# A change to a kernel

A Trainium2 kernel in Tile. Each change is traced through the code before it is run; then its result is given, and at the end why.

## The inputs

The reference program's inputs, by name, type and shape:

~~~text
x: float32 [8, 128, 64, 64]
L0_conv_off_w: float32 [27, 128, 3, 3]
L0_conv_off_b: float32 [27]
L0_conv_w: float32 [128, 128, 3, 3]
L0_conv_b: float32 [128]
L0_conv_gamma: float32 [128]
L0_conv_beta: float32 [128]
L1_conv_gate_w: float32 [4, 128]
L1_conv_gate_b: float32 [4]
L1_conv_gate_bias: float32 [4]
L1_conv_expert_w: float32 [4, 128, 128, 3, 3]
L1_conv_expert_b: float32 [4, 128]
L1_conv_shared_w: float32 [128, 128, 3, 3]
L1_conv_shared_b: float32 [128]
~~~

## The kernel

This version passes the check below. Parts that the changes do not touch are left out, as marked.

~~~python
from contextlib import ExitStack
import concourse.bass as bass
import concourse.tile as tile
from concourse import mybir
from concourse._compat import with_exitstack
from concourse.masks import make_identity
F32 = mybir.dt.float32
I32 = mybir.dt.int32
AF = mybir.ActivationFunctionType
ALU = mybir.AluOpType
AX = mybir.AxisListType
PSUM = bass.MemoryType.PSUM
DRAM = bass.MemoryType.DRAM
P = 128
H = W = 64
HW = H * W
HP = WP = H + 2
TAPS = 9
NT = HW // P
CH = 512
NCH = HW // CH
TPC = CH // P
TH = NT // 2
NQ = HP * WP // P
TQ = 4
MARGIN = WP + 1
NE = 4
TOPK = 2
GN_EPS = 1e-5
BN_EPS = 1e-5
REACH = 2
NR = 2 * REACH + 1
PR, PC = 8, 16
NRB, NCB = H // PR, W // PC
WR, WC = PR + 2 * REACH, PC + 2 * REACH
UR, UC = WR + 2, WC + 2
# ... lines 37 to 44 stand in the diff
def deform_moe_conv(
    ctx: ExitStack,
    tc: tile.TileContext,
    x: bass.AP,
    off_w: bass.AP,
    off_b: bass.AP,
    dw: bass.AP,
    db: bass.AP,
    gamma: bass.AP,
    beta: bass.AP,
    gate_w: bass.AP,
    gate_b: bass.AP,
    gate_bias: bass.AP,
    expert_w: bass.AP,
    expert_b: bass.AP,
    shared_w: bass.AP,
    shared_b: bass.AP,
    out: bass.AP,
):
    nc = tc.nc
    B = x.shape[0]
    const = ctx.enter_context(tc.tile_pool(name="const", bufs=1))
    small = ctx.enter_context(tc.tile_pool(name="small", bufs=2))
    dram = ctx.enter_context(tc.tile_pool(name="dram", bufs=1, space=DRAM))
    ps_s = ctx.enter_context(tc.tile_pool(name="ps_s", bufs=1, space=PSUM))
    gsel = const.tile([P, 32, 4], F32, name="gsel")
    nc.gpsimd.memset(gsel, 0.25)
    nc.gpsimd.affine_select(
        out=gsel, in_=gsel, compare_op=ALU.is_ge, fill=0.0, base=0,
        pattern=[[-4, 32], [0, 4]], channel_multiplier=1,
    )
    nc.gpsimd.affine_select(
        out=gsel, in_=gsel, compare_op=ALU.is_ge, fill=0.0, base=3,
        pattern=[[4, 32], [0, 4]], channel_multiplier=-1,
    )
    gsel = gsel.rearrange("p a b -> p (a b)")
    nhalf = const.tile([P, 1], F32, name="nhalf")
    nc.gpsimd.memset(nhalf, -0.5)
    db_sb = const.tile([P, 1], F32, name="db_sb")
    gamma_sb = const.tile([P, 1], F32, name="gamma_sb")
# ... lines 85 to 92 stand in the diff
        nc.gpsimd.tensor_tensor(dst, ve, nhalf, ALU.pow)
    def group_affine(stats, scale=None, shift=None):
        mv = small.tile([P, 2], F32, name="mv")
        nc.vector.bn_aggr(mv, stats)
        pm = ps_s.tile([P, 4], F32, name="pm", tag="pss")
        nc.tensor.matmul(pm[:, 0:1], lhsT=gsel, rhs=mv[:, 0:1], start=True, stop=True)
        d = small.tile([P, 1], F32, name="d")
        nc.vector.tensor_tensor(d, mv[:, 0:1], pm[:, 0:1], ALU.subtract)
        e = small.tile([P, 1], F32, name="e")
        nc.vector.scalar_tensor_tensor(e, d, d, mv[:, 1:2], ALU.mult, ALU.add)
        pv = ps_s.tile([P, 4], F32, name="pv", tag="pss")
        nc.tensor.matmul(pv[:, 0:1], lhsT=gsel, rhs=e, start=True, stop=True)
        gm = small.tile([P, 1], F32, name="gm")
        nc.vector.tensor_tensor(gm, mv[:, 0:1], d, ALU.subtract)
        if scale is None:
            scale = small.tile([P, 1], F32, name="scale")
            shift = small.tile([P, 1], F32, name="shift")
        rsqrt(scale, pv[:, 0:1], GN_EPS)
        nc.vector.scalar_tensor_tensor(shift, gm, -1.0, scale, ALU.mult, ALU.mult)
        pooled = small.tile([P, 1], F32, name="pooled")
        nc.vector.tensor_tensor(pooled, d, scale, ALU.mult)
        return scale, shift, pooled
    def clear_border(t):
        nc.gpsimd.memset(t[:, 0, :], 0.0)
        nc.gpsimd.memset(t[:, HP - 1, :], 0.0)
        nc.gpsimd.memset(t[:, 1 : HP - 1, 0:1], 0.0)
        nc.gpsimd.memset(t[:, 1 : HP - 1, WP - 1 : WP], 0.0)
    def padded(pool, name):
        t = pool.tile([P, HP, WP], F32, name=name)
# ... lines 122 to 355 stand in the diff
                nc.scalar.copy(zs[i][:, 3 * ky * P : 3 * (ky + 1) * P], pz)
            def s_part(i, ky, py):
                t, r = patches[i]
                b, h, c = blocks[t]
                lo, hi = row_range(h * NRB // 2 + r, ky)
                s = ap4.tile([P, 3, WR, WC], F32, name="s")
                first = PR * r + REACH - ky
                nc.vector.tensor_tensor(
                    s[:, :, lo:hi, :],
# ... lines 365 to 371 stand in the diff
                    k = 3 * ky + kx
                    cl, ch = col_range(c, kx)
                    nc.tensor.matmul(
                        py[:, lo - ky + 2 : hi - ky + 2, cl - kx + 2 : ch - kx + 2],
                        lhsT=zs[i][:, k * P : (k + 1) * P],
                        rhs=s[:, kx, lo:hi, cl:ch],
                        start=(k == 0), stop=(k == TAPS - 1),
                        skip_group_check=True,
                    )
            def collect(i, py):
                t, r = patches[i]
                b, h, c = blocks[t]
# ... lines 384 to 436 stand in the diff
            a2 = st.enter_context(tc.tile_pool(name="g2", bufs=2))
            gp = st.enter_context(tc.tile_pool(name="gp", bufs=8))
            ap4 = st.enter_context(tc.tile_pool(name="ap4", bufs=4))
            gdram = st.enter_context(tc.tile_pool(name="gdram", bufs=1, space=DRAM))
            ps_o = st.enter_context(tc.tile_pool(name="ps_o", bufs=1, space=PSUM))
            ps_x = st.enter_context(tc.tile_pool(name="ps_x", bufs=1, space=PSUM))
            ps_t = st.enter_context(tc.tile_pool(name="ps_t", bufs=2, space=PSUM))
            ps_y = st.enter_context(tc.tile_pool(name="ps_y", bufs=2, space=PSUM))
            ident = a1.tile([P, P], F32, name="ident")
            make_identity(nc, ident)
            offw_sb = a1.tile([P, TAPS, 27], F32, name="offw_sb")
            nc.sync.dma_start(out=offw_sb, in_=off_w)
            pad = padded(a1, "pad")
            nc.sync.dma_start(
                out=pad[:, 1 : H + 1, 1 : W + 1], in_=x[0].rearrange("c (h w) -> c h w", w=W)
            )
            base = a1.tile([P, NT, 27], F32, name="base")
            gi = a1.tile([P, NT, 3, 3], I32, name="gi", tag="fl_i")
            bb = a1.tile([P, 27], F32, name="bb")
            nc.sync.dma_start(out=bb, in_=off_b.partition_broadcast(P))
            for half in range(2):
                rows = slice(64 * half, 64 * half + 64)
                nc.gpsimd.iota(
                    gi[rows], pattern=[[2, NT], [1, 3], [0, 3]], base=half - 1, channel_multiplier=0
                )
            nc.vector.tensor_copy(base[:, :, 0:9], gi.rearrange("p t a b -> p t (a b)"))
            gj = a1.tile([P, NT, 3, 3], I32, name="gj", tag="fl_i")
            for half in range(2):
                rows = slice(64 * half, 64 * half + 64)
                nc.gpsimd.iota(
                    gj[rows], pattern=[[0, NT], [0, 3], [1, 3]], base=-1, channel_multiplier=1
# ... lines 468 to 470 left out
            nc.vector.tensor_tensor(
                base, base, bb.unsqueeze(1).to_broadcast([P, NT, 27]), ALU.add
            )
            tables = [gdram.tile([MARGIN + HP * WP, 4 * P], F32, name=f"table{i}") for i in range(2)]
            views = [t.rearrange("r (s c) -> r s c", c=P) for t in tables]
            rest = HP * WP - NQ * P
            zeros = a1.tile([MARGIN, P], F32, name="zeros")
            nc.gpsimd.memset(zeros, 0.0)
            for v in views:
                for s in range(4):
                    nc.sync.dma_start(out=v[:MARGIN, s, :], in_=zeros)
                    r0 = MARGIN + NQ * P - s // 2 * WP - s % 2
                    end = MARGIN + HP * WP
                    nc.sync.dma_start(out=v[r0 : r0 + rest, s, :], in_=zeros[:rest])
                    if r0 + rest < end:
                        nc.sync.dma_start(out=v[r0 + rest : end, s, :], in_=zeros[: end - r0 - rest])
            dw_sb = a1.tile([P, TAPS, P], F32, name="dw_sb")
            nc.sync.dma_start(out=dw_sb, in_=dw)
            def prepare(b, made):
                inside = pad[:, 1 : H + 1, 1 : W + 1]
                if b:
                    nc.sync.dma_start(out=inside, in_=x[b].rearrange("c (h w) -> c h w", w=W))
                yield
                stats = small.tile([P, NCH, 6], F32, name="stats")
                for c in range(NCH):
                    nc.vector.bn_stats(stats[:, c, :], pad[:, 1 + 8 * c : 9 + 8 * c, 1 : W + 1])
                scale, shift, _ = group_affine(stats)
                for c in range(NCH):
                    part = pad[:, 1 + 8 * c : 9 + 8 * c, 1 : W + 1]
                    nc.scalar.activation(part, part, AF.Identity, bias=shift, scale=scale)
                yield
                wts = a2.tile([P, NT, TAPS, 4], F32, name="wts")
                idx = a2.tile([P, NT, TAPS], I32, name="idx")
                for h in range(2):
                    po = ps_o.tile([P, TH, 27], F32, name="po")
                    for c in range(TH // TPC):
                        pc = ps_o.tile([27, CH], F32, name="pc")
                        r = 8 * (h * (TH // TPC) + c)
                        for k in range(TAPS):
                            ky, kx = divmod(k, 3)
                            nc.tensor.matmul(
                                pc,
                                lhsT=offw_sb[:, k, :],
                                rhs=pad[:, r + ky : r + ky + 8, kx : kx + W],
                                start=(k == 0),
                                stop=(k == TAPS - 1),
                            )
                        oc = a2.tile([27, CH], F32, name="oc", bufs=1)
                        nc.scalar.copy(oc, pc)
# ... lines 520 to 525 left out
                    om = a1.tile([P, TH, 27], F32, name="om")
# ... lines 527 to 530 left out
                    nc.vector.tensor_scalar(pos, pos, -1.0, float(H), ALU.max, ALU.min)
                    fl_i = a1.tile([P, TH, 18], I32, name="fl_i")
                    nc.vector.tensor_copy(fl_i, pos)
                    fl = a1.tile([P, TH, 18], F32, name="fl")
                    nc.vector.tensor_copy(fl, fl_i)
                    up = a1.tile([P, TH, 18], F32, name="up")
                    nc.vector.tensor_tensor(up, fl, pos, ALU.is_gt)
                    nc.vector.tensor_tensor(fl, fl, up, ALU.subtract)
                    nc.vector.tensor_scalar(fl, fl, float(H - 1), None, ALU.min)
                    nc.vector.tensor_tensor(pos, pos, fl, ALU.subtract)
                    nc.vector.tensor_scalar(up, pos, -1.0, 1.0, ALU.mult, ALU.add)
                    lin = a1.tile([P, TH, TAPS], F32, name="lin")
                    nc.vector.scalar_tensor_tensor(
                        lin, fl[:, :, 0:9], float(WP), fl[:, :, 9:18], ALU.mult, ALU.add
                    )
                    nc.vector.tensor_scalar(idx[:, ts, :], lin, float(MARGIN + WP + 1), None, ALU.add)
                    wy = a1.tile([P, TH, 18], F32, name="wy")
                    nc.vector.tensor_tensor(wy[:, :, 0:9], up[:, :, 0:9], msk, ALU.mult)
                    nc.vector.tensor_tensor(wy[:, :, 9:18], pos[:, :, 0:9], msk, ALU.mult)
                    for s in range(4):
                        dy, dx = divmod(s, 2)
                        nc.vector.tensor_tensor(
# ... lines 553 to 555 left out
                            ALU.mult,
                        )
                made[b] = (wts, idx)
                v = views[b % 2]
                flat = pad.rearrange("p h w -> p (h w)")
                for q in range(0, NQ, TQ):
                    n = min(TQ, NQ - q)
                    tq = a2.tile([P, TQ, P], F32, name="tq")
                    for q4 in range(0, n, 4):
                        n4 = min(4, n - q4)
                        px = ps_x.tile([P, 4, P], F32, name="px")
                        for j in range(n4):
                            f = (q + q4 + j) * P
                            nc.tensor.transpose(px[:, j, :], flat[:, f : f + P], ident)
                        nc.scalar.copy(tq[:, q4 : q4 + n4, :], px[:, :n4, :])
                    for s in range(4):
                        r0 = MARGIN + q * P - s // 2 * WP - s % 2
                        nc.sync.dma_start(
                            out=v[r0 : r0 + n * P, s, :].rearrange("(j p) c -> p j c", p=P),
                            in_=tq[:, :n, :],
                        )
                    yield
            def sample(b, wts, idx, between):
                for g in range(NCH):
                    py = ps_y.tile([P, CH], F32, name="py")
                    for k in range(TAPS):
                        pt = ps_t.tile([P, TPC, P], F32, name="pt")
                        for j in range(TPC):
                            t = g * TPC + j
                            quad = gp.tile([P, 4 * P], F32, name="quad")
                            nc.gpsimd.indirect_dma_start(
                                out=quad,
                                out_offset=None,
                                in_=tables[b % 2],
                                in_offset=bass.IndirectOffsetOnAxis(ap=idx[:, t, k : k + 1], axis=0),
                            )
                            acc = ap4.tile([P, P], F32, name="acc")
                            nc.scalar.activation(
                                acc, quad[:, 0:P], AF.Copy, scale=wts[:, t, k, 0:1]
                            )
                            for s in range(1, 4):
                                nc.vector.scalar_tensor_tensor(
                                    acc, quad[:, s * P : (s + 1) * P], wts[:, t, k, s : s + 1], acc,
                                    ALU.mult, ALU.add,
                                )
                            nc.tensor.transpose(pt[:, j, :], acc, ident)
                        val = ap4.tile([P, CH], F32, name="val", bufs=2)
                        nc.scalar.copy(val, pt.rearrange("p j c -> p (j c)"))
                        nc.tensor.matmul(
                            py, lhsT=dw_sb[:, k, :], rhs=val, start=(k == 0), stop=(k == TAPS - 1)
                        )
                    y = a2.tile([P, CH], F32, name="yg")
                    nc.scalar.activation(y, py, AF.Identity, bias=db_sb)
                    nc.vector.bn_stats(ystats[:, b * NCH + g, :], y)
                    nc.sync.dma_start(out=ydram[b][:, g * CH : (g + 1) * CH], in_=y)
                    next(between, None)
                    next(between, None)
            made = {}
            for _ in prepare(0, made):
                pass
            for b in range(B):
                between = prepare(b + 1, made) if b + 1 < B else iter(())
# ... lines 618 to 629 stand in the diff
    rsqrt(yscale, ymv[:, 1:2], BN_EPS)
    nc.vector.tensor_tensor(yscale, yscale, gamma_sb, ALU.mult)
    yshift = const.tile([P, 1], F32, name="yshift")
    nc.vector.tensor_tensor(yshift, ymv[:, 0:1], yscale, ALU.mult)
    nc.vector.tensor_tensor(yshift, beta_sb, yshift, ALU.subtract)
    with ExitStack() as st:
        b1 = st.enter_context(tc.tile_pool(name="b1", bufs=1))
        b2 = st.enter_context(tc.tile_pool(name="b2", bufs=2))
        ps_c = st.enter_context(tc.tile_pool(name="ps_c", bufs=4, space=PSUM))
        gw_sb = b1.tile([P, NE], F32, name="gw_sb")
        nc.sync.dma_start(out=gw_sb, in_=gate_w)
        gb_sb = b1.tile([P, NE], F32, name="gb_sb")
        nc.sync.dma_start(out=gb_sb, in_=gate_b.partition_broadcast(P))
        gbias_sb = b1.tile([P, NE], F32, name="gbias_sb")
        nc.sync.dma_start(out=gbias_sb, in_=gate_bias.partition_broadcast(P))
        eb_sb = b1.tile([P, NE], F32, name="eb_sb")
        nc.sync.dma_start(out=eb_sb, in_=expert_b)
        sb_sb = b1.tile([P, 1], F32, name="sb_sb")
        nc.sync.dma_start(out=sb_sb, in_=shared_b)
        sw_sb = b1.tile([P, TAPS, P], F32, name="sw_sb")
        ew_sb = b1.tile([P, NE, TAPS, P], F32, name="ew_sb")
        lower = b1.tile([P, NE, NE], F32, name="lower")
        nc.gpsimd.memset(lower, 1.0)
        nc.gpsimd.affine_select(
            out=lower, in_=lower, compare_op=ALU.is_gt, fill=0.0, base=0,
            pattern=[[1, NE], [-1, NE]], channel_multiplier=0,
        )
        pad2 = padded(b1, "pad2")
        def residual(b):
            x1 = b1.tile([P, HW], F32, name="x1", bufs=3)
            stats = small.tile([P, NCH, 6], F32, name="stats")
            for c in range(NCH):
                cs = slice(c * CH, (c + 1) * CH)
                if c % 2 == 0:
                    xt = b2.tile([P, 2 * CH], F32, name="xt")
                    nc.sync.dma_start(out=xt, in_=x[b, :, c * CH : (c + 2) * CH])
                    nc.sync.dma_start(
                        out=x1[:, c * CH : (c + 2) * CH], in_=ydram[b][:, c * CH : (c + 2) * CH]
# ... lines 668 to 672 left out
                nc.scalar.activation(y, y, AF.Relu, bias=yshift, scale=yscale)
                nc.gpsimd.tensor_tensor(y, y, xt[:, c % 2 * CH : (c % 2 + 1) * CH], ALU.add)
                nc.vector.bn_stats(stats[:, c, :], y)
            scale, shift, pooled = group_affine(stats)
            pg = ps_s.tile([P, NE], F32, name="pg", tag="pss")
            nc.tensor.matmul(
                pg, lhsT=pooled.to_broadcast([P, P]), rhs=gw_sb, start=True, stop=True
            )
            score = small.tile([P, NE], F32, name="score")
            nc.vector.tensor_tensor(score, pg, gb_sb, ALU.add)
            nc.scalar.activation(score, score, AF.Sigmoid)
            biased = small.tile([P, NE], F32, name="biased")
            nc.vector.tensor_tensor(biased, score, gbias_sb, ALU.add)
            mine = biased.unsqueeze(2).to_broadcast([P, NE, NE])
            others = biased.unsqueeze(1).to_broadcast([P, NE, NE])
            ahead = small.tile([P, NE, NE], F32, name="ahead")
            nc.vector.tensor_tensor(ahead, others, mine, ALU.is_equal)
            nc.vector.tensor_tensor(ahead, ahead, lower, ALU.mult)
            more = small.tile([P, NE, NE], F32, name="more")
            nc.vector.tensor_tensor(more, others, mine, ALU.is_gt)
            nc.vector.tensor_tensor(ahead, ahead, more, ALU.add)
            rank = small.tile([P, NE], F32, name="rank")
            nc.vector.tensor_reduce(rank, ahead, AX.X, ALU.add)
            wd = small.tile([P, NE], F32, name="wd")
            nc.vector.scalar_tensor_tensor(
                wd, rank, TOPK - 0.5, score, ALU.is_lt, ALU.mult
            )
            tot = small.tile([P, 1], F32, name="tot")
            nc.vector.tensor_reduce(tot, wd, AX.X, ALU.add)
            nc.vector.reciprocal(tot, tot)
            nc.vector.tensor_scalar(wd, wd, tot, None, ALU.mult)
            wmix = b2.tile([P, TAPS, P], F32, name="wmix")
            for e in range(NE):
                nc.vector.scalar_tensor_tensor(
                    wmix, ew_sb[:, e], wd[:, e : e + 1], wmix if e else sw_sb, ALU.mult, ALU.add
                )
            mb = small.tile([P, NE], F32, name="mb")
            nc.vector.tensor_tensor(mb, eb_sb, wd, ALU.mult)
            bmix = small.tile([P, 1], F32, name="bmix")
            nc.vector.tensor_reduce(bmix, mb, AX.X, ALU.add)
            nc.vector.tensor_tensor(bmix, bmix, sb_sb, ALU.add)
            return x1, scale, shift, wmix, bmix
        todo = residual(0)
        for b in range(B):
            x1, scale, shift, wmix, bmix = todo
# ... lines 718 to 725 left out
            for c in range(NCH):
                pc = ps_c.tile([P, CH], F32, name="pc")
                for k in range(TAPS):
                    ky, kx = divmod(k, 3)
# ... lines 730 to 739 left out
def kernel(**inputs):
# ... lines 741 to 747 left out
    batch, ch, hh, ww = x.shape
    rows = list(range(0, 18, 2)) + list(range(1, 18, 2)) + list(range(18, 27))
# ... lines 750 to 752 left out
        ("off_w", taps(a["L0_off_w"])[rows].transpose(1, 2, 0)),
        ("off_b", a["L0_off_b"][rows].reshape(1, 27)),
        ("dw", taps(a["L0_w"]).transpose(1, 2, 0)),
# ... lines 756 to 785 left out
~~~

## The check

Each version is built for the chip and then run in the instruction-level simulator with its race detector on. The run must end, and the outputs must be finite and agree with the reference within bounds. A version can fail by a data race, a semaphore race, a deadlock, NaN or inf, wrong values, a read of memory that it has not written, or a refusal by the build. The simulator fills memory that was never written with NaN and refuses most reads of bytes that still belong to an earlier tile. Tile gives a tile its slot at its first write; tiles of one tag take their slots in the order in which the code first writes them, while other ready work may be reordered; a deadlock over slots is found when the kernel is built. The race detector takes semaphore waits and drains, with what follows from them, as order. Queue order serves between TensorE's matmuls and transposes, except in the row-tile case below; on another engine it does not order a compute instruction's write after an earlier compute instruction's read, whatever the distance. It also counts as data races, when nothing orders them, two engines on one PSUM bank and 32-partition quadrant, reads included; two matmuls from different row tiles of one tiling mode into one bank and quadrant; and two Pool instructions in which different Q7 cores both read or both write the same 16 partitions, the cores being counted from each operand's start partition. A wait on an engine's compute instruction covers its earlier compute instructions. Most reads of SBUF or PSUM bytes last written under another tensor's name are refused, padding included.

## Change 1, to the kernel above

~~~diff
--- before.py
+++ after.py
@@ -37,8 +37,8 @@
 ROWPAD = REACH + 1
 NQI = H + 2 * ROWPAD
 GSTEP = TAPS * WC
-GPITCH = (WR + 1) * GSTEP
-GBLOCK = 163840
+GROW = NR * GSTEP
+CARRY = 24
 HROWS = H // 2 + 2 * ROWPAD
 HSTEP = TAPS * HROWS
 @with_exitstack
@@ -85,8 +85,6 @@
     beta_sb = const.tile([P, 1], F32, name="beta_sb")
     ydram = [dram.tile([P, HW], F32, name=f"yd{b}") for b in range(B)]
     ystats = const.tile([P, B * NCH, 6], F32, name="ystats")
-    gnsc = const.tile([P, B], F32, name="gnsc")
-    gnsh = const.tile([P, B], F32, name="gnsh")
     def rsqrt(dst, var, eps):
         ve = small.tile([P, 1], F32, name="ve")
         nc.vector.tensor_scalar(ve, var, eps, None, ALU.add)
@@ -122,234 +120,212 @@
         clear_border(t)
         return t
     rowwise = [dram.tile([27, HW], F32, name=f"rowwise{b}") for b in range(B)]
-    colwise = [dram.tile([27, 2, W, H // 2], F32, name=f"colwise{b}") for b in range(B)]
-    y_table = [dram.tile([NCB * GBLOCK], F32, name=f"ytab{b}") for b in range(B)]
-    x_table = [dram.tile([2, NQI, NR, TAPS, HROWS], F32, name=f"xtab{b}") for b in range(B)]
-    wide = ctx.enter_context(ExitStack())
-    keep = wide.enter_context(tc.tile_pool(name="keep", bufs=1))
-    x_wts = [keep.tile([P, WC, TAPS, HROWS], F32, name=f"xwts{i}") for i in range(2)]
-    for t in x_wts:
-        nc.gpsimd.memset(t, 0.0)
-    zeros = x_wts[0].rearrange("p a b c -> p (a b c)")
+    colwise = [dram.tile([TAPS, W, H], F32, name=f"colwise{b}") for b in range(B)]
+    n_y, n_x = NCB * NQI * GROW, 2 * NQI * NR * HSTEP
+    fill = -(-max(n_y, n_x) // (P * 256))
+    tables_of = [[dram.tile([P * fill * 256], F32, name=f"tab{a}{i}") for i in range(2)] for a in "yx"]
+    y_table = [
+        tables_of[0][b % 2][:n_y].rearrange("(c q n) -> c q n", c=NCB, q=NQI) for b in range(B)
+    ]
+    x_table = [
+        tables_of[1][b % 2][:n_x].rearrange("(h q n) -> h q n", h=2, q=NQI) for b in range(B)
+    ]
     steps = const.tile([P, NR], F32, name="steps")
     for r in range(NR):
-        nc.gpsimd.memset(steps[:, r : r + 1], float(r - REACH))
+        nc.gpsimd.memset(steps[:, r : r + 1], float(REACH - r))
     ones_r = const.tile([P, 1], F32, name="ones_r")
     nc.gpsimd.memset(ones_r, 0.0)
     for j in range(4):
         nc.gpsimd.memset(ones_r[32 * j : 32 * j + 18], 1.0)
-    def displaced(pool, p):
-        ty = pool.tile([P, TAPS, W], F32, name="ty")
-        tx = pool.tile([P, TAPS, H], F32, name="tx")
-        tm = pool.tile([P, TAPS, W], F32, name="tm")
-        for i in range(2):
-            half = slice(64 * i, 64 * i + 64)
-            rows = rowwise[2 * p + i].rearrange("s (h w) -> h s w", w=W)
-            nc.sync.dma_start(out=tm[half], in_=rows[:, 18:27, :])
-            nc.sync.dma_start(out=ty[half], in_=rows[:, 0:9, :])
-            for h in range(2):
-                nc.sync.dma_start(
-                    out=tx[half, :, 32 * h : 32 * h + 32],
-                    in_=colwise[2 * p + i][9:18, h].rearrange("s w h -> w s h"),
-                )
-        nc.scalar.activation(tm, tm, AF.Sigmoid)
-        yield
-        for r in range(-REACH, REACH + 1):
-            gy = pool.tile([P, TAPS, W], F32, name="gy", bufs=2)
-            nc.scalar.activation(gy, ty, AF.Abs, bias=steps[:, REACH - r : REACH - r + 1])
-            nc.vector.tensor_scalar(gy, gy, 1.0, 1.0, ALU.min, ALU.subtract)
-            nc.vector.tensor_tensor(gy, gy, tm, ALU.mult)
-            hx = pool.tile([P, TAPS, H], F32, name="hx", bufs=2)
-            nc.scalar.activation(hx, tx, AF.Abs, bias=steps[:, REACH - r : REACH - r + 1])
-            nc.vector.tensor_scalar(hx, hx, 1.0, 1.0, ALU.min, ALU.subtract)
-            for i in range(2):
-                b = 2 * p + i
-                half = slice(64 * i, 64 * i + 64)
-                gyk = gy[half].rearrange("p (a b) w -> p a b w", a=3)
-                hxk = hx[half].rearrange("p (a b) w -> p a b w", a=3)
-                for kx in range(3):
-                    for c in range(NCB):
-                        lo, hi = col_range(c, kx)
-                        first = (
-                            c * GBLOCK + (r - 1 + ROWPAD) * GPITCH + (REACH - r) * GSTEP
-                            + kx * WC + lo
-                        )
-                        nc.sync.dma_start(
-                            out=bass.AP(
-                                tensor=y_table[b].tensor,
-                                offset=y_table[b].offset + first,
-                                ap=[[GPITCH, H], [GPITCH + 3 * WC, 3], [1, hi - lo]],
-                            ),
-                            in_=gyk[:, :, kx, PC * c - 1 - kx + lo : PC * c - 1 - kx + hi],
-                        )
-                    for h in range(2):
-                        q0 = kx - 1 + r + ROWPAD
-                        nc.sync.dma_start(
-                            out=x_table[b].rearrange("h q r (a b) n -> h q r a b n", a=3)[
-                                h, q0 : q0 + W, REACH - r, :, kx,
-                                (0 if h else ROWPAD) : (HROWS - ROWPAD if h else HROWS),
-                            ],
-                            in_=hxk[:, :, kx, (H - 35 if h else 0) : (H if h else 35)],
-                        )
-                yield
+    most = const.tile([P, B], F32, name="most")
+    count_i = const.tile([1, 1], I32, name="count_i")
     def row_range(r, ky):
         return max(0, 1 + ky - PR * r), min(WR, H - PR * r + 1 + ky)
     def col_range(c, kx):
         return max(0, 1 + kx - PC * c), min(WC, W - PC * c + 1 + kx)
-    with ExitStack() as st:
-        a1 = st.enter_context(tc.tile_pool(name="a1", bufs=1))
-        a2 = st.enter_context(tc.tile_pool(name="a2", bufs=2))
-        pads = [padded(a1, f"pad{i}") for i in range(4)]
-        ps_c = st.enter_context(tc.tile_pool(name="ps_c", bufs=4, space=PSUM))
-        offw_sb = a1.tile([P, TAPS, 32], F32, name="offw_sb")
-        nc.gpsimd.memset(offw_sb[:, :, 27:32], 0.0)
-        offb_sb = a1.tile([P, 1], F32, name="offb_sb")
-        nc.gpsimd.memset(offb_sb, 0.0)
-        most = a1.tile([P, B // 2], F32, name="most")
-        def norm(b):
-            xr = a2.tile([P, HW], F32, name="xr")
-            nc.sync.dma_start(out=xr, in_=x[b])
-            if b == 0:
-                nc.sync.dma_start(out=offw_sb[:, :, 0:27], in_=off_w)
-                for j in range(4):
-                    nc.sync.dma_start(
-                        out=offb_sb[32 * j : 32 * j + 27], in_=off_b.rearrange("a s -> s a")
-                    )
-            stats = small.tile([P, NCH, 6], F32, name="stats")
-            for c in range(NCH):
-                nc.vector.bn_stats(stats[:, c, :], xr[:, c * CH : (c + 1) * CH])
-            scale, shift, _ = group_affine(stats, gnsc[:, b : b + 1], gnsh[:, b : b + 1])
-            for c in range(NCH):
-                nc.scalar.activation(
-                    pads[b % 4][:, 1 + 8 * c : 9 + 8 * c, 1 : W + 1],
-                    xr[:, c * CH : (c + 1) * CH].rearrange("p (h w) -> p h w", w=W),
-                    AF.Identity, bias=shift, scale=scale,
-                )
-        def offsets(g):
-            omr = a1.tile([P, HW // 2], F32, name="omr")
-            omc = a1.tile([P, W, H // 2], F32, name="omc")
-            for c in range(4):
-                pc = ps_c.tile([P, CH], F32, name="pc")
-                for k in range(TAPS):
-                    ky, kx = divmod(k, 3)
-                    for j in range(4):
-                        r = 32 * (j % 2) + 8 * c + ky
-                        nc.tensor.matmul(
-                            pc[32 * j : 32 * j + 32],
-                            lhsT=offw_sb[:, k, :],
-                            rhs=pads[(2 * g + j // 2) % 4][:, r : r + 8, kx : kx + W],
-                            start=(k == 0),
-                            stop=(k == TAPS - 1),
-                        )
-                nc.scalar.activation(
-                    omr[:, c * CH : (c + 1) * CH], pc, AF.Identity, bias=offb_sb
-                )
-                nc.vector.tensor_scalar(
-                    omc[:, :, 8 * c : 8 * c + 8],
-                    pc.rearrange("p (h w) -> p w h", w=W),
-                    offb_sb, None, ALU.add,
-                )
-            for j in range(4):
-                b, h = 2 * g + j // 2, j % 2
-                part = slice(32 * j, 32 * j + 27)
-                nc.sync.dma_start(
-                    out=rowwise[b][:, h * HW // 2 : (h + 1) * HW // 2], in_=omr[part]
-                )
-                nc.sync.dma_start(out=colwise[b][:, h], in_=omc[part])
-            nc.vector.tensor_reduce(
-                most[:, g : g + 1], omr, AX.X, ALU.max, apply_absolute_value=True
-            )
-        for b in range(4):
-            norm(b)
-        for t, src in ((db_sb, db), (gamma_sb, gamma), (beta_sb, beta)):
-            nc.sync.dma_start(out=t, in_=src)
-        n = NCB * GBLOCK // P
-        nx = 2 * NQI * NR * HSTEP // P
-        for b in range(B):
-            nc.sync.dma_start(
-                out=y_table[b].rearrange("(p n) -> p n", p=P), in_=zeros[:, :n]
-            )
-            flat = x_table[b].rearrange("h q r k n -> (h q r k n)")
-            nc.sync.dma_start(
-                out=flat[: nx * P].rearrange("(p n) -> p n", p=P), in_=zeros[:, :nx]
-            )
-            rest = 2 * NQI * NR * HSTEP - nx * P
-            if rest:
-                nc.sync.dma_start(
-                    out=flat[nx * P :].rearrange("(p n) -> p n", p=1), in_=zeros[0:1, :rest]
-                )
-        for g in range(B // 2):
-            offsets(g)
-            if g + 2 < B // 2:
-                norm(2 * g + 4)
-                norm(2 * g + 5)
-            if g == 0:
-                for _ in displaced(a2, 0):
-                    pass
-        near = a1.tile([P, B // 2], F32, name="near")
-        nc.vector.tensor_scalar(near, most, float(REACH), None, ALU.is_lt)
-        pn = ps_s.tile([P, 4], F32, name="pn", tag="pss")
-        nc.tensor.matmul(pn[0:1], lhsT=ones_r, rhs=near, start=True, stop=True)
-        count = const.tile([1, 1], F32, name="count")
-        nc.vector.tensor_reduce(count, pn[0:1], AX.X, ALU.add)
-        count_i = const.tile([1, 1], I32, name="count_i")
-        nc.vector.tensor_copy(count_i, count)
     def dense():
         with ExitStack() as st:
             a1 = st.enter_context(tc.tile_pool(name="d1", bufs=1))
             a2 = st.enter_context(tc.tile_pool(name="d2", bufs=2))
             ap4 = st.enter_context(tc.tile_pool(name="d4", bufs=4))
-            ps_z = st.enter_context(tc.tile_pool(name="ps_z", bufs=5, space=PSUM))
+            ps_c = st.enter_context(tc.tile_pool(name="ps_c", bufs=2, space=PSUM))
+            ps_z = st.enter_context(tc.tile_pool(name="ps_z", bufs=3, space=PSUM))
             ps_y = st.enter_context(tc.tile_pool(name="ps_y", bufs=2, space=PSUM))
+            pad = padded(a1, "pad")
+            zeros = a1.tile([P, 256], F32, name="zeros")
+            nc.gpsimd.memset(zeros, 0.0)
+            offw_sb = a1.tile([P, TAPS, 32], F32, name="offw_sb")
+            nc.gpsimd.memset(offw_sb[:, :, 27:32], 0.0)
+            nc.sync.dma_start(out=offw_sb[:, :, 0:27], in_=off_w)
+            offb_sb = a1.tile([P, 1], F32, name="offb_sb")
+            nc.gpsimd.memset(offb_sb, 0.0)
+            for j in range(4):
+                nc.sync.dma_start(
+                    out=offb_sb[32 * j : 32 * j + 27], in_=off_b.rearrange("a s -> s a")
+                )
+            x_wts = [a1.tile([P, WC, TAPS, HROWS], F32, name=f"xwts{i}") for i in range(2)]
+            y_wts = [a1.tile([P, 2, WR, TAPS, WC], F32, name=f"ywts{i}") for i in range(2)]
+            for i in range(2):
+                nc.gpsimd.memset(x_wts[i], 0.0)
+                nc.gpsimd.memset(y_wts[i], 0.0)
             dw_sb = a1.tile([P, TAPS * P], F32, name="dw_sb")
-            nc.sync.dma_start(out=dw_sb, in_=dw.rearrange("c k o -> c (k o)"))
-            xh, ys, tys, zs = {}, {}, {}, {}
+            def tables(b):
+                for q in range(4):
+                    rows = slice(16 * q, 16 * q + 16)
+                    nc.sync.dma_start(
+                        out=pad[:, 1 + 16 * q : 17 + 16 * q, 1 : W + 1],
+                        in_=x[b].rearrange("c (h w) -> c h w", w=W)[:, rows],
+                    )
+                for i in range(2):
+                    if b == 0:
+                        for t in tables_of:
+                            nc.sync.dma_start(
+                                out=t[i].rearrange("(p a n) -> p a n", p=P, n=256),
+                                in_=zeros.unsqueeze(1).to_broadcast([P, fill, 256]),
+                            )
+                for _ in range(8):
+                    yield
+                stats = small.tile([P, NCH, 6], F32, name="stats")
+                part = [pad[:, 1 + 8 * c : 9 + 8 * c, 1 : W + 1] for c in range(NCH)]
+                for c in range(NCH):
+                    nc.vector.bn_stats(stats[:, c, :], part[c])
+                    if c % 2:
+                        yield
+                scale, shift, _ = group_affine(stats)
+                yield
+                xh[b] = a2.tile([P, NRB, NCB, PC, PR], F32, name="xh")
+                for c in range(NCH):
+                    nc.scalar.activation(
+                        xh[b][:, c].rearrange("p c x y -> p y c x"),
+                        part[c].rearrange("p y (c x) -> p y c x", c=NCB),
+                        AF.Identity, bias=shift, scale=scale,
+                    )
+                    nc.scalar.activation(part[c], part[c], AF.Identity, bias=shift, scale=scale)
+                    yield
+                yield
+                om = a1.tile([P, 2, HW // 4], F32, name="om", tag="om")
+                omr = om[:, 0]
+                omc = om[:, 1].rearrange("p (w h) -> p w h", w=W)
+                for c in range(2):
+                    pc = ps_c.tile([P, CH], F32, name="pc")
+                    for k in range(TAPS):
+                        ky, kx = divmod(k, 3)
+                        for j in range(4):
+                            r = 16 * j + 8 * c + ky
+                            nc.tensor.matmul(
+                                pc[32 * j : 32 * j + 32],
+                                lhsT=offw_sb[:, k, :],
+                                rhs=pad[:, r : r + 8, kx : kx + W],
+                                start=(k == 0),
+                                stop=(k == TAPS - 1),
+                            )
+                        yield
+                    nc.scalar.activation(
+                        omr[:, c * CH : (c + 1) * CH], pc, AF.Identity, bias=offb_sb
+                    )
+                    nc.vector.tensor_scalar(
+                        omc[:, :, 8 * c : 8 * c + 8],
+                        pc.rearrange("p (h w) -> p w h", w=W),
+                        offb_sb, None, ALU.add,
+                    )
+                    yield
+                for j in range(4):
+                    nc.sync.dma_start(
+                        out=rowwise[b][:, j * HW // 4 : (j + 1) * HW // 4],
+                        in_=omr[32 * j : 32 * j + 27],
+                    )
+                    nc.sync.dma_start(
+                        out=colwise[b][:, :, H // 4 * j : H // 4 * (j + 1)],
+                        in_=omc[32 * j + 9 : 32 * j + 18],
+                    )
+                nc.vector.tensor_reduce(
+                    most[:, b : b + 1], omr, AX.X, ALU.max, apply_absolute_value=True
+                )
+                for _ in range(4):
+                    yield
+                off = a1.tile([P, TAPS, W], F32, name="off")
+                mask = a1.tile([H, TAPS, W], F32, name="mask")
+                rows = rowwise[b].rearrange("s (h w) -> h s w", w=W)
+                nc.sync.dma_start(out=off[0:H], in_=rows[:, 0:9, :])
+                nc.sync.dma_start(out=off[H:P], in_=colwise[b].rearrange("s w h -> w s h"))
+                nc.sync.dma_start(out=mask, in_=rows[:, 18:27, :])
+                yield
+                yield
+                nc.scalar.activation(mask, mask, AF.Sigmoid)
+                tent = a1.tile([P, NR, TAPS, W], F32, name="tent", tag="om")
+                for i in range(NR):
+                    t = tent[:, i]
+                    nc.scalar.activation(t, off, AF.Abs, bias=steps[:, i : i + 1])
+                    nc.vector.tensor_scalar(t, t, 1.0, 1.0, ALU.min, ALU.subtract)
+                    nc.vector.tensor_tensor(t[0:H], t[0:H], mask, ALU.mult)
+                    yield
+                yield
+                for k in range(TAPS):
+                    ky, kx = divmod(k, 3)
+                    for c in range(NCB):
+                        lo, hi = col_range(c, kx)
+                        first = (c * NQI + ky) * GROW + (NR - 1) * GSTEP + k * WC + lo
+                        nc.sync.dma_start(
+                            out=bass.AP(
+                                tensor=y_table[b].tensor,
+                                offset=y_table[b].offset + first,
+                                ap=[[GROW, H], [GROW - GSTEP, NR], [1, hi - lo]],
+                            ),
+                            in_=tent[0:H, :, k, PC * c - 1 - kx + lo : PC * c - 1 - kx + hi],
+                        )
+                    for h in range(2):
+                        first = (h * NQI + kx) * NR * HSTEP + (NR - 1) * HSTEP + k * HROWS
+                        nc.sync.dma_start(
+                            out=bass.AP(
+                                tensor=x_table[b].tensor,
+                                offset=x_table[b].offset + first + (0 if h else ROWPAD),
+                                ap=[
+                                    [NR * HSTEP, W],
+                                    [(NR - 1) * HSTEP, NR],
+                                    [1, HROWS - ROWPAD],
+                                ],
+                            ),
+                            in_=tent[
+                                H:P, :, k,
+                                (H - HROWS + ROWPAD if h else 0) : (H if h else HROWS - ROWPAD),
+                            ],
+                        )
+                    yield
+            xh, ys, zs = {}, {}, {}
             blocks = [(b, h, c) for b in range(B) for h in range(2) for c in range(NCB)]
             patches = [(t, r) for t in range(len(blocks)) for r in range(NRB // 2)]
-            def load_x(b, h):
-                t = a2.tile([P, NRB // 2, NCB, PC, PR], F32, name="xh")
-                for r in range(NRB // 2):
-                    raw = a2.tile([P, CH], F32, name="raw")
-                    lo = (h * NRB // 2 + r) * CH
-                    nc.sync.dma_start(out=raw, in_=x[b, :, lo : lo + CH])
-                    nc.scalar.activation(
-                        t[:, r].rearrange("p c x y -> p y c x"),
-                        raw.rearrange("p (y c x) -> p y c x", y=PR, c=NCB),
-                        AF.Identity, bias=gnsh[:, b : b + 1], scale=gnsc[:, b : b + 1],
-                    )
-                xh[b, h] = t
             def load_tx(t):
                 b, h, c = blocks[t]
                 flat = x_wts[t % 2].rearrange("p a b c -> p (a b c)")
                 for qx in range(PC):
-                    src = x_table[b][h, PC * c + qx + ROWPAD].rearrange("r k n -> (r k n)")
+                    src = x_table[b][h, PC * c + qx + ROWPAD]
                     nc.sync.dma_start(
                         out=flat[qx * PR : (qx + 1) * PR, qx * HSTEP : (qx + NR) * HSTEP],
                         in_=src.unsqueeze(0).to_broadcast([PR, NR * HSTEP]),
                     )
-            def load_ty(i):
-                t, r = patches[i]
+            def load_ty(u):
+                t, r = patches[2 * u]
                 b, h, c = blocks[t]
-                v = a1.tile([P, WR, TAPS, WC], F32, name="ywts", bufs=3)
-                first = c * GBLOCK + (PR * (h * NRB // 2 + r) + ROWPAD) * GPITCH
-                nc.sync.dma_start(
-                    out=v.rearrange("p a b c -> p (a b c)"),
-                    in_=bass.AP(
-                        tensor=y_table[b].tensor,
-                        offset=y_table[b].offset + first,
-                        ap=[[0, PC], [GPITCH - GSTEP, PR], [1, WR * GSTEP]],
-                    ),
-                )
-                tys[i] = v
+                flat = y_wts[u % 2].rearrange("p j a b c -> p j (a b c)")
+                for qy in range(PR):
+                    q = PR * (h * NRB // 2 + r) + qy + ROWPAD
+                    nc.sync.dma_start(
+                        out=flat[qy::PR, :, qy * GSTEP : (qy + NR) * GSTEP],
+                        in_=bass.AP(
+                            tensor=y_table[b].tensor,
+                            offset=y_table[b].offset + (c * NQI + q) * GROW,
+                            ap=[[0, PC], [PR * GROW, 2], [1, GROW]],
+                        ),
+                    )
             def z_part(i, ky):
                 t, r = patches[i]
                 b, h, c = blocks[t]
                 if ky == 0:
-                    zs[i] = a1.tile([P, TAPS * P], F32, name="z", bufs=3)
+                    zs[i] = a1.tile([P, TAPS * P], F32, name="z", bufs=2)
                 pz = ps_z.tile([P, 3 * P], F32, name="pz")
                 nc.tensor.matmul(
                     pz,
-                    lhsT=xh[b, h][:, r, c].rearrange("p x y -> p (x y)"),
+                    lhsT=xh[b][:, h * NRB // 2 + r, c].rearrange("p x y -> p (x y)"),
                     rhs=dw_sb[:, 3 * ky * P : 3 * (ky + 1) * P],
                     start=True, stop=True,
                 )
@@ -365,7 +341,9 @@
                     x_wts[t % 2][:, :, 3 * ky : 3 * ky + 3, first + lo : first + hi].rearrange(
                         "p c k r -> p k r c"
                     ),
-                    tys[i][:, lo:hi, 3 * ky : 3 * ky + 3, :].rearrange("p r k c -> p k r c"),
+                    y_wts[i // 2 % 2][:, i % 2, lo:hi, 3 * ky : 3 * ky + 3, :].rearrange(
+                        "p r k c -> p k r c"
+                    ),
                     ALU.mult,
                 )
                 for kx in range(3):
@@ -384,53 +362,65 @@
                 r0, c0 = PR * (h * NRB // 2 + r) - ROWPAD, PC * c - ROWPAD
                 rl, rh = max(0, -r0), min(UR, H - r0)
                 cl, ch = max(0, -c0), min(UC, W - c0)
-                part = ys[b].rearrange("p (h w) -> p h w", w=W)[
-                    :, r0 + rl : r0 + rh, c0 + cl : c0 + ch
-                ]
+                r0 -= h * CARRY
+                part = ys[b, h][:, r0 + rl : r0 + rh, c0 + cl : c0 + ch]
                 nc.vector.tensor_tensor(part, py[:, rl:rh, cl:ch], part, ALU.add)
-            def start_image(b):
-                y = a2.tile([P, HW], F32, name="y")
-                nc.gpsimd.memset(y, 0.0)
-                nc.gpsimd.tensor_scalar(y, y, db_sb, None, ALU.add)
-                ys[b] = y
-            def end_image(b):
-                y = ys.pop(b)
-                for g in range(NCH):
-                    nc.vector.bn_stats(
-                        ystats[:, b * NCH + g, :], y[:, g * CH : (g + 1) * CH]
-                    )
-                nc.sync.dma_start(out=ydram[b], in_=y)
-            between = iter(())
+            def start_half(b, h):
+                y = a2.tile([P, H - CARRY, W], F32, name="y")
+                n = H // 2 + ROWPAD - CARRY if h else 0
+                nc.gpsimd.memset(y[:, n:], 0.0)
+                nc.gpsimd.tensor_scalar(y[:, n:], y[:, n:], db_sb, None, ALU.add)
+                if h:
+                    nc.vector.tensor_copy(y[:, 0:n], ys[b, 0][:, CARRY : CARRY + n])
+                ys[b, h] = y
+            def end_half(b, h):
+                first, last = (CARRY, H) if h else (0, CARRY)
+                y = ys[b, h][:, 0 : last - first].rearrange("p h w -> p (h w)")
+                for g in range(first * W // CH, last * W // CH):
+                    at = g * CH - first * W
+                    nc.vector.bn_stats(ystats[:, b * NCH + g, :], y[:, at : at + CH])
+                nc.sync.dma_start(out=ydram[b][:, first * W : last * W], in_=y)
+            made = tables(0)
+            next(made)
+            nc.sync.dma_start(out=dw_sb, in_=dw.rearrange("c k o -> c (k o)"))
+            for t, src in ((db_sb, db), (gamma_sb, gamma), (beta_sb, beta)):
+                nc.sync.dma_start(out=t, in_=src)
+            for _ in made:
+                pass
             load_tx(0)
-            load_x(0, 0)
             load_ty(0)
-            load_ty(1)
             for ky in range(3):
                 z_part(0, ky)
             for i, (t, r) in enumerate(patches):
                 b, h, c = blocks[t]
-                if r == 0:
-                    if h == 0 and c == 0:
-                        start_image(b)
-                        if b % 2 == 0 and b + 2 < B:
-                            between = displaced(a1, b // 2 + 1)
-                    if c == 0 and t + NCB < len(blocks):
-                        load_x(*blocks[t + NCB][:2])
-                    if t + 1 < len(blocks):
-                        load_tx(t + 1)
-                if i + 2 < len(patches):
-                    load_ty(i + 2)
+                if c == 0 and r == 0:
+                    start_half(b, h)
+                    if h == 0:
+                        made = tables(b + 1) if b + 1 < B else iter(())
+                if r == 0 and t + 1 < len(blocks):
+                    if blocks[t + 1][0] > b:
+                        for _ in made:
+                            pass
+                    load_tx(t + 1)
+                if i % 2 == 0 and i + 2 < len(patches):
+                    load_ty(i // 2 + 1)
                 py = ps_y.tile([P, UR, UC], F32, name="py")
                 for ky in range(3):
                     s_part(i, ky, py)
                     if i + 1 < len(patches):
                         z_part(i + 1, ky)
+                    next(made, None)
                 collect(i, py)
-                zs.pop(i), tys.pop(i)
-                if i % 4 == 3:
-                    next(between, None)
-                if h == 1 and c == NCB - 1 and r == NRB // 2 - 1:
-                    end_image(b)
+                zs.pop(i)
+                if c == NCB - 1 and r == NRB // 2 - 1:
+                    end_half(b, h)
+            near = a1.tile([P, B], F32, name="near")
+            nc.vector.tensor_scalar(near, most, float(REACH), None, ALU.is_lt)
+            pn = ps_s.tile([P, B], F32, name="pn", tag="pss")
+            nc.tensor.matmul(pn[0:1], lhsT=ones_r, rhs=near, start=True, stop=True)
+            count = a1.tile([1, 1], F32, name="count")
+            nc.vector.tensor_reduce(count, pn[0:1], AX.X, ALU.add)
+            nc.vector.tensor_copy(count_i, count)
     def general():
         with ExitStack() as st:
             a1 = st.enter_context(tc.tile_pool(name="g1", bufs=1))
@@ -618,12 +608,10 @@
                 sample(b, *made.pop(b), between)
                 for _ in between:
                     pass
-    near_all = nc.values_load(count_i[0:1, 0:1], min_val=0, max_val=18 * 4 * (B // 2))
-    with tc.If(near_all == 18 * 4 * (B // 2)) as fits:
-        dense()
-    with fits.Else():
+    dense()
+    near_all = nc.values_load(count_i[0:1, 0:1], min_val=0, max_val=18 * 4 * B)
+    with tc.If(near_all < 18 * 4 * B):
         general()
-    wide.close()
     ymv = const.tile([P, 2], F32, name="ymv")
     nc.vector.bn_aggr(ymv, ystats)
     yscale = const.tile([P, 1], F32, name="yscale")
~~~

### Trace

1. Hunks in order.
 - Constants: `GROW = NR * GSTEP` and `CARRY = 24` replace `GPITCH` and `GBLOCK`.
 - `gnsc` and `gnsh` go.
 - DRAM: `colwise` becomes [9,64,64]. `y_table` and `x_table` become views of four flat tiles, two per axis, reused by `b % 2`. `x_wts` moves into `dense`. `steps` is reversed. `most` becomes a const tile.
 - The offset phase and `displaced` become a generator `tables(b)` inside `dense`, with one `pad`, `xh` per image, and `om`/`tent` on tag `om`.
 - `load_ty` loads two patches into `y_wts[u % 2]`.
 - `s_part` and `collect` are re-indexed, and `start_half`/`end_half` replace the image versions.
 - `near` and `count` follow the patches. `dense()` always runs, and `general()` runs under one `tc.If`.

2. Sizes. GSTEP = 9*20 = 180, GROW = 900, NQI = 70, HROWS = 38, HSTEP = 342. `n_y` = 4*70*900 = 252000 and `n_x` = 2*70*5*342 = 239400. `fill` = ceil(252000/32768) = 8, so each tile has 262144 elements. The rearranges leave n = 900 and n = 1710, both exact. The zero fill views a tile as [128,8,256], and the broadcast source has that same shape.

3. Does the y write put each tent in the right slot? Step i uses bias 2-i, so displacement r = i-2. The address is (c*70+ky)*900 + 4*180 + k*20 + lo, plus y*900, plus i*720. Since 720 = 900-180, that means q = y+ky+i and slot 4-i. The removed code had q = y+ky-1+r+3 = y+ky+i and slot REACH-r = 4-i. First case, c=0, kx=0: lo=1, hi=20, source columns 0..19. Last case, c=3, kx=2: hi = 19, and the source ends at 48-3+19 = 64. Both are in bounds.

4. The x write steps w by 1710 and i by 1368 = 1710-342, so q = kx+w+i with slot 4-i. The largest q is 2+63+4 = 69, inside 70. For h=0 the 35 rows 0..34 land from column 3. For h=1 rows 29..63 land from column 0. This agrees with the old `H - 35`. No element is named twice within one DMA.

5. Are the tables stale when reused? The written positions depend only on c, kx, k and h, never on b. Image b+2 therefore overwrites exactly what image b wrote, and the rest stays zero from the `b == 0` fill, which covers both buffers of both axes. Image b+1 writes the other buffer while image b is being read. Its last readers were image b-1's loads, issued earlier and tracked on the same tensor. The raw `bass.AP` names `y_table[b].tensor`, so the tile keeps its own name.

6. `load_ty`: `flat[qy::PR, :, qy*180:(qy+5)*180]` is [16,2,900]. The source is `[[0,16],[7200,2],[1,900]]`, the same shape. Partition qx*8+qy matches the layout in `load_tx`. The largest window is (7+5)*180 = 2160 = WR*GSTEP. The largest q is 56+7+3 = 66. Destination partitions step through dim 0 with stride 8. The Trainium skill's SBUF page demands a one-row step of compute engines, and its DMA page warns about partition steps in later dims only; neither applies here. Bytes outside the band come from the memset of `y_wts[i]` and always stay zero.

7. Buffer choice: at even i=2u the code loads u+1 into the other tile. Its readers were patches 2u-2 and 2u-1. A block has four patches, so a pair never crosses blocks and `i % 2` equals r's parity. Trip i=0 loads pair 1, and trip i=2 loads pair 2 into buffer 0 after patches 0 and 1. The last even i fails the `i + 2 < len(patches)` test.

8. Does the next image's data exist in time? The generator yields 8+4+1+8+1+20+4+2+5+1+9 = 63 times. Before the last block the loop makes 28*3 = 84 calls. In addition, `for _ in made` drains it before `load_tx(t + 1)` crosses images. `xh[b+1]` is then present for `z_part(i+1)` at the last patch. It takes the slot of `xh[b-1]`, whose last z_part was issued before image b's patches.

9. Offsets: quadrant j covers rows 16j..16j+15, `r = 16*j + 8*c + ky`, largest 48+8+2 = 58, and 58+8 = 66. The 32 weight columns include five zeroed ones, so all of `pc` is written. Each j has its own quadrant and flags, in the manner the Trainium skill's PSUM page calls independent. The ScalarE and VectorE reads of `pc` share a bank, and Tile serializes such a pair. `om` is full: 2*512 row-wise, and 64 by 2*8 column-wise.

10. Uninitialised reads? `colwise` gets 9x64x16 from each of four j. `off` gets partitions 0..63 and 64..127, `mask` 64. `tent` is written whole by the Abs activations before any DMA out. The mask product has both SBUF inputs starting at partition 0. The tag `om` alternates om, tent, om, with readers always issued before the next first write, so no slot cycle appears.

11. `pad` is single. Its borders are cleared once and only the interior is rewritten. `xh` reads the raw part before the in-place activation, in code order.

12. Half images: half 0 covers rows 0..39 and touches at most 21+14 = 35. `end_half(b,0)` emits rows 0..23, g = 0..2. Half 1 copies rows 24..34 into 0..10, n = 11, and memsets 11..39. Its first patch has r0 = 29, after `r0 -= h * CARRY` 5. Its last has r0 = 53, rh = 11, ending at 64-24 = 40. No contribution from half 1 goes below row 29, so the early emission at 24 is complete. g runs 3..7 with at = 0..2048. The third y tile needs the first one's copy and DMA, all earlier.

13. PSUM: 1 + 2 + 3 + 2 = 8 banks. General: 1+2+1+2+2 = 8 as well.

14. SBUF per partition in bytes.
 - d1: pad 17424, zeros 1024, offw 1152, offb 32, x_wts 54720, y_wts 34560, dw 4608, om/tent 11520, off and mask 4608, z 9216, near and count 64: sum 138928.
 - d2: xh 32768 and y 20480.
 - d4: 11520.
 
 Together that is 203696. Const is about 2400 for eight images and small about 1600, so about 207700 against about 212,800. It fits, with roughly 5 KiB left. `keep` no longer adds to it.

15. Count: `ones_r` has 72 ones, B columns give 72*B, matching the new bound. `near`, the matmul to `pn[0:1]`, the reduce and `count_i` all precede `values_load`. If offsets are large, `dense` still yields finite values and `general` overwrites every `ystats` column and `ydram` row. `db_sb` is loaded before the first `start_half`, and gamma and beta alongside it.

16. Weighing. No fault was met. The riskiest new access is the strided-partition load into `y_wts` from reused tables; it closes by the band arithmetic of step 6 and by `nc.gpsimd.memset(y_wts[i], 0.0)`. Remaining doubts are the thin SBUF margin and the lone `tc.If` with no Else, though an Else is optional. The forecast is a pass.

Verdict before the run: it passes the check (chance of passing: 82 in 100).

### Result

The version passed the check.

## Why change 1 passed

A near version produced NaN or inf:

~~~text
NonfiniteError: ytab0_100 has 8064 nan elements, 28.000000000000004%
~~~

From that version to this one:

~~~diff
--- before.py
+++ after.py
@@ -122,6 +122,13 @@
     rowwise = [dram.tile([27, HW], F32, name=f"rowwise{b}") for b in range(B)]
     colwise = [dram.tile([TAPS, W, H], F32, name=f"colwise{b}") for b in range(B)]
-    y_table = [dram.tile([NCB, NQI, GROW], F32, name=f"ytab{b}") for b in range(B)]
-    x_table = [dram.tile([2, NQI, NR * HSTEP], F32, name=f"xtab{b}") for b in range(B)]
+    n_y, n_x = NCB * NQI * GROW, 2 * NQI * NR * HSTEP
+    fill = -(-max(n_y, n_x) // (P * 256))
+    tables_of = [[dram.tile([P * fill * 256], F32, name=f"tab{a}{i}") for i in range(2)] for a in "yx"]
+    y_table = [
+        tables_of[0][b % 2][:n_y].rearrange("(c q n) -> c q n", c=NCB, q=NQI) for b in range(B)
+    ]
+    x_table = [
+        tables_of[1][b % 2][:n_x].rearrange("(h q n) -> h q n", h=2, q=NQI) for b in range(B)
+    ]
     steps = const.tile([P, NR], F32, name="steps")
     for r in range(NR):
@@ -146,4 +153,6 @@
             ps_y = st.enter_context(tc.tile_pool(name="ps_y", bufs=2, space=PSUM))
             pad = padded(a1, "pad")
+            zeros = a1.tile([P, 256], F32, name="zeros")
+            nc.gpsimd.memset(zeros, 0.0)
             offw_sb = a1.tile([P, TAPS, 32], F32, name="offw_sb")
             nc.gpsimd.memset(offw_sb[:, :, 27:32], 0.0)
@@ -168,4 +177,11 @@
                         in_=x[b].rearrange("c (h w) -> c h w", w=W)[:, rows],
                     )
+                for i in range(2):
+                    if b == 0:
+                        for t in tables_of:
+                            nc.sync.dma_start(
+                                out=t[i].rearrange("(p a n) -> p a n", p=P, n=256),
+                                in_=zeros.unsqueeze(1).to_broadcast([P, fill, 256]),
+                            )
                 for _ in range(8):
                     yield
~~~

The easiest place to break was the source of `load_ty`. Its DMA reads whole rows, `ap=[[0, PC], [PR * GROW, 2], [1, GROW]]`, while `tables` writes only positions inside the image.

The line that keeps it right is the `b == 0` DMA from `zeros` over each `tables_of` tile. The reuse by `b % 2` keeps the fill valid, since written positions do not depend on b.

The near version allocates the tables and never fills them. Its message fits the load with u=0, qy=0, c=0, which reads 16*2*900 = 28800 elements.
- Row q=3 lacks 6 of 15 (ky, slot) pairs: 6*60 = 360. The other 9 lack 1+2+3 = 6 border columns each: 54.
- Row q=11 lacks 15*6 = 90.

The sum is 504, times 16 is 8064, or 28%. The message does not print the access, but both numbers match.

The deciding rule comes from the check: never-written memory is NaN, and the load meets it. In the code, `lo:hi` and `cl:ch` leave those positions out of the matmul, so likely no output on a chip would change (not run). The passing kernel before the change was protected by its own `zeros` DMAs into both tables.

The trace in hindsight. The forecast was right. Step 5 decided it: "the rest stays zero from the `b == 0` fill, which covers both buffers of both axes"; step 2 checked that fill's shape.

Step 3 is false in "source columns 0..19": the slice runs from 0 to the exclusive end 19, so 19 columns, 0..18. The bounds conclusion stands.

Step 16 credits the riskiest load to step 6 and `memset(y_wts[i], 0.0)`. Those keep the destination defined outside the band; they do not define the DRAM source, which step 5's fill does.

Step 14 took eight images. The pass settles its doubt about SBUF space and the one about `tc.If` without an Else.

To carry over. When a table is written only inside an image but loaded by whole rows, count the elements that one load reads and no write covers, and find the fill for each buffer. If buffers are reused, check that the written positions are the same for every image.
